# A change to a kernel

A Trainium2 kernel in Tile for eight cores. Each change is traced through the code before it is run; then its result is given, and at the end why.

## The inputs

From the reference program:

~~~python
kernel_name = 'mk_sandwich_d1_jaxref_r8_cba5d4'
~~~

The reference program's inputs, by name, type and shape, before any split over the cores:

~~~text
L0_attn_x: bfloat16 [16, 256, 256]
L0_attn_Wq_w: bfloat16 [256, 256]
L0_attn_Wdkv_w: bfloat16 [64, 256]
L0_attn_Wuk_w: bfloat16 [256, 64]
L0_attn_Wuv_w: bfloat16 [256, 64]
L0_attn_Wo_w: bfloat16 [256, 256]
L0_ffn_router_w: bfloat16 [256, 8]
L0_ffn_gate_up_w: bfloat16 [8, 256, 256]
L0_ffn_down_w: bfloat16 [8, 128, 256]
L0_ffn_shared_gate_w: bfloat16 [256, 128]
L0_ffn_shared_up_w: bfloat16 [256, 128]
L0_ffn_shared_down_w: bfloat16 [128, 256]
~~~

## The kernel

This version passes the check below. Lines that stand in the diff are not repeated here, as marked.

~~~python
import concourse.bass as bass
import concourse.tile as tile
from concourse import mybir
from contextlib import ExitStack
F32 = mybir.dt.float32
F16 = mybir.dt.float16
BF16 = mybir.dt.bfloat16
ACT = mybir.ActivationFunctionType
ALU = mybir.AluOpType
EPS = 1e-5
def input_shard_spec():
    return {"L0_attn_x": (("core_a", "core_b", "hbm"), None, None)}
def kernel(tc, ins, outs):
    nc = tc.nc
    out = outs[0]
    x_d = ins["L0_attn_x"]
    with ExitStack() as es:
        cst = es.enter_context(tc.tile_pool(name="cst", bufs=1))
        wrk = es.enter_context(tc.tile_pool(name="wrk", bufs=2))
        pss = es.enter_context(tc.tile_pool(name="pss", bufs=4, space=bass.MemoryType.PSUM))
        psc = es.enter_context(tc.tile_pool(name="psc", bufs=2, space=bass.MemoryType.PSUM))
        psy = es.enter_context(tc.tile_pool(name="psy", bufs=2, space=bass.MemoryType.PSUM))
        def bank(pool, name, dt=F32):
# ... lines 24 to 47 stand in the diff
        tri = cst.tile([128, 128], F16, name="tri")
        mhalf = cst.tile([128, 1], F32, name="mhalf")
        st_all = cst.tile([128, 16, 9], F32, name="st_all")
        zw = cst.tile([128, 512], F16, name="zw")
        nc.vector.memset(zw[:], 0.0)
        def ident(t):
            nc.vector.memset(t[:], 0.0)
            nc.gpsimd.affine_select(out=t[:], in_=t[:], compare_op=ALU.not_equal, fill=1.0, base=0, pattern=[[-1, 128]], channel_multiplier=1)
        nc.vector.memset(st_all[:], 0.0)
        nc.vector.memset(st_all[:, :, 8:9], 256.0 * EPS)
# ... lines 58 to 270 stand in the diff
~~~

## The check

Each version is built for the chip and then run in the instruction-level simulator with its race detector on. The run must end, and the outputs must be finite and agree with the reference within bounds. A version can fail by a data race, a semaphore race, a deadlock, NaN or inf, wrong values, a read of memory that it has not written, or a refusal by the build. The simulator fills memory that was never written with NaN and refuses most reads of bytes that still belong to an earlier tile. Tile gives a tile its slot at its first write; tiles of one tag take their slots in the order in which the code first writes them, while other ready work may be reordered; a deadlock over slots is found when the kernel is built.

## Change 1, to the kernel above

~~~diff
--- before.py
+++ after.py
@@ -24,24 +24,24 @@
             return pool.tile([128, 512 if dt == F32 else 1024], dt, tag="b", name=name)
         x_sb = cst.tile([128, 4, 256], BF16, name="x_sb")
         xv = x_d[:, :, :].rearrange("s (t p) c -> p (s t) c", p=128)
-        def wload(eng, name, shape, ap):
+        def wload(name, shape, ap):
             t = cst.tile(shape, BF16, name=name)
-            eng.dma_start(out=t[:], in_=ap)
+            nc.sync.dma_start(out=t[:], in_=ap)
             return t
         rows = lambda w: w[:, :].rearrange("(k p) c -> p k c", p=128)
         nc.sync.dma_start(out=x_sb[:, 0:2, :], in_=xv[:, 0:2, :])
-        wq = wload(nc.scalar, "wq", [128, 2, 256], rows(ins["L0_attn_Wq_w"]))
-        wdkv = wload(nc.sync, "wdkv", [64, 256], ins["L0_attn_Wdkv_w"][:, :])
-        wuk = wload(nc.scalar, "wuk", [128, 2, 64], rows(ins["L0_attn_Wuk_w"]))
+        wuk = wload("wuk", [128, 2, 64], rows(ins["L0_attn_Wuk_w"]))
+        wq = wload("wq", [128, 2, 256], rows(ins["L0_attn_Wq_w"]))
+        wdkv = wload("wdkv", [64, 256], ins["L0_attn_Wdkv_w"][:, :])
+        wo = wload("wo", [128, 2, 256], rows(ins["L0_attn_Wo_w"]))
+        wuv = wload("wuv", [128, 2, 64], rows(ins["L0_attn_Wuv_w"]))
         nc.sync.dma_start(out=x_sb[:, 2:4, :], in_=xv[:, 2:4, :])
-        wo = wload(nc.sync, "wo", [128, 2, 256], rows(ins["L0_attn_Wo_w"]))
-        wuv = wload(nc.sync, "wuv", [128, 2, 64], rows(ins["L0_attn_Wuv_w"]))
-        wr = wload(nc.sync, "wr", [128, 2, 8], rows(ins["L0_ffn_router_w"]))
-        wsg = wload(nc.sync, "wsg", [128, 2, 128], rows(ins["L0_ffn_shared_gate_w"]))
-        wsu = wload(nc.sync, "wsu", [128, 2, 128], rows(ins["L0_ffn_shared_up_w"]))
-        wsd = wload(nc.sync, "wsd", [128, 256], ins["L0_ffn_shared_down_w"][:, :])
-        wgu = wload(nc.sync, "wgu", [128, 8, 2, 256], ins["L0_ffn_gate_up_w"][:, :, :].rearrange("e (k p) f -> p e k f", p=128))
-        wdn = wload(nc.sync, "wdn", [128, 8, 256], ins["L0_ffn_down_w"][:, :, :].rearrange("e i d -> i e d"))
+        wr = wload("wr", [128, 2, 8], rows(ins["L0_ffn_router_w"]))
+        wsg = wload("wsg", [128, 2, 128], rows(ins["L0_ffn_shared_gate_w"]))
+        wsu = wload("wsu", [128, 2, 128], rows(ins["L0_ffn_shared_up_w"]))
+        wsd = wload("wsd", [128, 256], ins["L0_ffn_shared_down_w"][:, :])
+        wgu = wload("wgu", [128, 8, 2, 256], ins["L0_ffn_gate_up_w"][:, :, :].rearrange("e (k p) f -> p e k f", p=128))
+        wdn = wload("wdn", [128, 8, 256], ins["L0_ffn_down_w"][:, :, :].rearrange("e i d -> i e d"))
         idb = cst.tile([128, 128], BF16, name="idb")
         idh = cst.tile([128, 128], F16, name="idh")
         idf = cst.tile([128, 128], F32, name="idf")
@@ -58,213 +58,361 @@
         nc.vector.memset(mhalf[:], -0.5)
         ident(idb)
         ident(idh)
-        nc.vector.memset(tri[:], 0.0)
-        nc.gpsimd.affine_select(out=tri[:], in_=tri[:], compare_op=ALU.is_ge, fill=-60000.0, base=0, pattern=[[1, 128]], channel_multiplier=-1)
+        nc.vector.memset(tri[:], 1.0)
+        nc.gpsimd.affine_select(out=tri[:], in_=tri[:], compare_op=ALU.is_ge, fill=0.0, base=0, pattern=[[1, 128]], channel_multiplier=-1)
         ident(idf)
         ke = cst.tile([64, 2, 256], F16, name="ke")
         nc.vector.memset(ke[:], 0.0)
         v_sb = cst.tile([128, 4, 16, 17], F16, name="v_sb")
         nc.gpsimd.memset(v_sb[:, :, :, 16:17], 1.0)
         wps = bank(pss, "warm")
-        for _ in range(6):
+        for _ in range(7):
             nc.tensor.matmul(wps[:], zw[:, 0:128], zw[:], start=True, stop=True)
-        def stats(i, src, name):
+        OPS = []
+        BY = {}
+        def op(name, eng, dur, deps, fn, alloc=None, reads=(), after=(), boost=0.0):
+            o = dict(name=name, eng=eng, dur=dur, deps=list(deps), fn=fn, alloc=alloc, reads=list(reads), after=list(after), boost=boost)
+            OPS.append(o)
+            BY[name] = o
+        C = {}
+        def sb(key, shape, dt, bufs=4):
+            tag = key.split(".")[0]
+            C[key] = wrk.tile(shape, dt, tag=tag, name=tag, bufs=bufs)
+            return C[key]
+        def ps(pool, key, dt=F32):
+            C[key] = bank(pool, key.replace(".", "_"), dt)
+            return C[key]
+        def copy(eng, o, i):
+            return nc.scalar.copy(o, i) if eng == "A" else nc.vector.tensor_copy(o, i)
+        def cd(eng, cols):
+            return 0.07 + cols * (0.00083 if eng == "A" else 0.00104)
+        def pe(n, cols):
+            return n * max(cols / 1900.0, 0.04) + 0.02
+        def stats(tag, i, src, src_dep, reads=(), r_out=None, boost=0.0):
             st = st_all[:, i, :]
-            mv = wrk.tile([128, 2], F32, tag="mv_" + name, name="mv_" + name, bufs=4)
-            nc.vector.bn_stats(st[:, 0:6], src)
-            nc.vector.bn_aggr(mv[:], st)
-            r = wrk.tile([128, 1], F32, tag="r_" + name, name="r_" + name, bufs=4)
-            nc.gpsimd.tensor_tensor(r[:], mv[:, 1:2], mhalf[:], ALU.pow)
-            return mv, r
-        def wT(w, name):
-            ps = bank(pss, name + "_ps", BF16)
-            t = cst.tile([128, 2, 256], BF16, name=name)
+            op(tag + ".bn", "D", 0.335, [src_dep], lambda: nc.vector.bn_stats(st[:, 0:6], src()), reads=reads, boost=boost)
+            op(tag + ".ag", "D", 0.08, [tag + ".bn"], lambda: nc.vector.bn_aggr(sb(tag + ".mv", [128, 2], F32)[:], st), boost=boost)
+            def pw():
+                r = sb(tag + ".r", [128, 1], F32)[:] if r_out is None else r_out()
+                C[tag + ".rr"] = r
+                nc.gpsimd.tensor_tensor(r, C[tag + ".mv"][:, 1:2], mhalf[:], ALU.pow)
+            op(tag + ".pw", "G", 0.51, [tag + ".ag"], pw, boost=boost + 5)
+        ARR = {"x0": 11.05, "wuk": 11.35, "wq": 11.8, "wdkv": 12.1, "wo": 12.5, "wuv": 12.9, "x1": 13.3, "wr": 13.7, "wsh": 15.0, "wgu": 18.2, "wdn": 20}
+        wqT = cst.tile([128, 2, 256], F16, name="wqT")
+        woT = cst.tile([128, 2, 256], BF16, name="woT")
+        mk = cst.tile([128, 2, 2, 256], F16, name="mk")
+        nv = cst.tile([128, 2, 256], F16, name="nv")
+        ve = cst.tile([64, 256], F16, name="ve")
+        xhT = cst.tile([128, 4, 2, 128], F16, name="xhT")
+        qT = cst.tile([128, 4, 2, 128], F16, name="qT")
+        kT = cst.tile([128, 4, 4, 128], F16, name="kT")
+        xc = cst.tile([128, 4, 256], F32, name="xc")
+        def wT(w, t, nm, eng):
+            def f():
+                p = ps(psc, nm + "T.ps", BF16)
+                for k in range(2):
+                    for o in range(2):
+                        nc.tensor.transpose(p[:, k * 256 + o * 128 : k * 256 + o * 128 + 128], w[:, o, k * 128 : (k + 1) * 128], idb[:])
+            op(nm + "T.mm", "P", pe(4, 128), [nm], f, alloc=("psc", nm + "T.ps"))
+            op(nm + "T", eng, cd(eng, 512), [nm + "T.mm"], lambda: copy(eng, t[:], C[nm + "T.ps"][:, 0:512].rearrange("p (k o) -> p k o", k=2)), reads=[nm + "T.ps"])
+        def f_ke():
+            p = ps(pss, "ke.ps")
             for k in range(2):
-                for o in range(2):
-                    nc.tensor.transpose(ps[:, k * 256 + o * 128 : k * 256 + o * 128 + 128], w[:, o, k * 128 : (k + 1) * 128], idb[:])
-            nc.scalar.copy(t[:], ps[:, 0:512].rearrange("p (k o) -> p k o", k=2))
-            return t
-        xhT = cst.tile([128, 2, 512], F16, name="xhT")
-        xc = cst.tile([128, 4, 256], F32, name="xc")
-        mx_ = []
-        def ln1(s):
-            ps = bank(psc, "xhT_ps", F16)
-            for t in range(2):
-                tt = 2 * s + t
-                mv, r = stats(tt, x_sb[:, tt, :], "ln1")
-                mx_.append(mv)
-                xh = wrk.tile([128, 256], F16, tag="xh", name="xh")
-                nc.vector.tensor_scalar(xh[:], x_sb[:, tt, :], mv[:, 0:1], r[:], ALU.subtract, ALU.mult)
+                nc.tensor.matmul(p[0:64, 0:256], wuk[:, k, :], wq[:, k, :], start=(k == 0), stop=(k == 1))
+        def f_kec(e):
+            kv = C["ke.ps"][0:64, 0:256].rearrange("l (h e s) -> l h e s", e=2, s=16)
+            nc.scalar.copy(ke[:, e, :].rearrange("l (h e s) -> l h e s", e=2, s=16)[:, :, e, :], kv[:, :, e, :])
+        op("ke.mm", "P", 0.43, ["wuk", "wq"], f_ke, alloc=("pss", "ke.ps"))
+        for e in range(2):
+            op("ke%d" % e, "A", 0.18, ["ke.mm"], lambda e=e: f_kec(e), reads=["ke.ps"])
+        wT(wq, wqT, "wq", "A")
+        def f_mk(k):
+            nc.tensor.matmul(ps(pss, "mk%d.ps" % k)[:], wdkv[:, k * 128 : (k + 1) * 128], ke[:].rearrange("l e o -> l (e o)"), start=True, stop=True)
+        for k, eng in ((0, "A"), (1, "D")):
+            op("mk%d.mm" % k, "P", 0.4, ["ke0", "ke1", "wdkv"], lambda k=k: f_mk(k), alloc=("pss", "mk%d.ps" % k))
+            op("mk%d" % k, eng, cd(eng, 512), ["mk%d.mm" % k], lambda k=k, eng=eng: copy(eng, mk[:, k], C["mk%d.ps" % k][:].rearrange("p (e o) -> p e o", e=2)), reads=["mk%d.ps" % k])
+        wT(wo, woT, "wo", "A")
+        def f_ve():
+            p = ps(psc, "ve.ps")
+            for k in range(2):
+                nc.tensor.matmul(p[0:64, 0:256], wuv[:, k, :], woT[:, k, :], start=(k == 0), stop=(k == 1))
+        op("ve.mm", "P", pe(2, 256), ["woT", "wuv"], f_ve, alloc=("psc", "ve.ps"))
+        op("ve", "A", 0.28, ["ve.mm"], lambda: nc.scalar.copy(ve[:], C["ve.ps"][0:64, 0:256]), reads=["ve.ps"])
+        def f_nv():
+            p = ps(psc, "nv.ps")
+            for k in range(2):
+                nc.tensor.matmul(p[:, k * 256 : (k + 1) * 256], wdkv[:, k * 128 : (k + 1) * 128], ve[:], start=True, stop=True)
+        op("nv.mm", "P", pe(2, 256), ["ve"], f_nv, alloc=("psc", "nv.ps"))
+        op("nv", "A", 0.48, ["nv.mm"], lambda: nc.scalar.copy(nv[:], C["nv.ps"][:].rearrange("p (k o) -> p k o", k=2)), reads=["nv.ps"])
+        def proj(tt):
+            T = "%d" % tt
+            stats("l1." + T, tt, lambda: x_sb[:, tt, :], "x%d" % (tt // 2))
+            mv = lambda: C["l1." + T + ".mv"]
+            op("xh." + T, "D", 0.256, ["l1." + T + ".pw"], lambda: nc.vector.tensor_scalar(sb("xh." + T, [128, 256], F16)[:], x_sb[:, tt, :], mv()[:, 0:1], C["l1." + T + ".rr"], ALU.subtract, ALU.mult))
+            op("xc." + T, "G", 0.9, ["l1." + T + ".ag"], lambda: nc.gpsimd.tensor_scalar(xc[:, tt, :], x_sb[:, tt, :], mv()[:, 0:1], None, ALU.subtract), after=["l1.1.pw"] if tt < 2 else ["l1.3.pw"])
+            def f_t():
+                p = ps(psc, "xhT.ps." + T, F16)
                 for k in range(2):
-                    nc.tensor.transpose(ps[:, k * 256 + t * 128 : k * 256 + t * 128 + 128], xh[:, k * 128 : (k + 1) * 128], idh[:])
-            nc.vector.tensor_copy(xhT[:, :, s * 256 : (s + 1) * 256], ps[:, 0:512].rearrange("p (k t) -> p k t", k=2))
-            for t in range(2):
-                tt = 2 * s + t
-                nc.gpsimd.tensor_scalar(xc[:, tt, :], x_sb[:, tt, :], mx_[tt][:, 0:1], None, ALU.subtract)
-        ln1(0)
-        wqT = wT(wq, "wqT")
-        wdT = cst.tile([128, 2, 64], BF16, name="wdT")
-        ps = bank(pss, "wdT_ps", BF16)
-        for k in range(2):
-            nc.tensor.transpose(ps[:, k * 64 : k * 64 + 64], wdkv[:, k * 128 : (k + 1) * 128], idb[0:64, 0:64])
-        nc.scalar.copy(wdT[:], ps[:, 0:128].rearrange("p (k o) -> p k o", k=2))
-        ps = bank(pss, "ke_ps")
-        for k in range(2):
-            nc.tensor.matmul(ps[0:64, 0:256], wuk[:, k, :], wq[:, k, :], start=(k == 0), stop=(k == 1))
-        kv = ps[0:64, 0:256].rearrange("l (h e s) -> l h e s", e=2, s=16)
-        for e in range(2):
-            nc.scalar.copy(ke[:, e, :].rearrange("l (h e s) -> l h e s", e=2, s=16)[:, :, e, :], kv[:, :, e, :])
-        ckT = cst.tile([64, 512], F16, name="ckT")
-        qT = cst.tile([128, 2, 512], F16, name="qT")
-        kT = cst.tile([128, 2, 2, 512], F16, name="kT")
-        def proj(s):
-            ts = slice(s * 256, (s + 1) * 256)
-            ps = bank(pss, "ck_ps")
-            for k in range(2):
-                nc.tensor.matmul(ps[0:64, 0:256], wdT[:, k, :], xhT[:, k, ts], start=(k == 0), stop=(k == 1))
-            nc.vector.tensor_copy(ckT[:, ts], ps[0:64, 0:256])
-            ps = bank(pss, "q_ps")
-            for g in range(2):
+                    nc.tensor.transpose(p[:, k * 128 : k * 128 + 128], C["xh." + T][:, k * 128 : (k + 1) * 128], idh[:])
+            op("xhT.mm." + T, "P", pe(2, 128), ["xh." + T], f_t, alloc=("psc", "xhT.ps." + T))
+            op("xhT." + T, "D", 0.2, ["xhT.mm." + T], lambda: nc.vector.tensor_copy(xhT[:, tt], C["xhT.ps." + T][:, 0:256].rearrange("p (k t) -> p k t", k=2)), reads=["xhT.ps." + T])
+            def f_k():
+                p = ps(psy, "k.ps." + T)
+                for eg in range(4):
+                    e, g = eg // 2, eg % 2
+                    for k in range(2):
+                        nc.tensor.matmul(p[:, eg * 128 : (eg + 1) * 128], mk[:, k, e, g * 128 : (g + 1) * 128], xhT[:, tt, k, :], start=(k == 0), stop=(k == 1))
+            def f_q():
+                p = ps(psy, "q.ps." + T)
+                for g in range(2):
+                    for k in range(2):
+                        nc.tensor.matmul(p[:, g * 128 : (g + 1) * 128], wqT[:, k, g * 128 : (g + 1) * 128], xhT[:, tt, k, :], start=(k == 0), stop=(k == 1))
+            def f_v():
+                p = ps(psy, "v.ps." + T)
                 for k in range(2):
-                    nc.tensor.matmul(ps[:, g * 256 : (g + 1) * 256], wqT[:, k, g * 128 : (g + 1) * 128], xhT[:, k, ts], start=(k == 0), stop=(k == 1))
-            nc.scalar.copy(qT[:, :, ts], ps[:].rearrange("p (g t) -> p g t", g=2))
-            for g in range(2):
-                ps = bank(pss, "k_ps")
-                for e in range(2):
-                    nc.tensor.matmul(ps[:, e * 256 : (e + 1) * 256], ke[:, e, g * 128 : (g + 1) * 128], ckT[:, ts], start=True, stop=True)
-                if g == 0:
-                    nc.vector.tensor_copy(kT[:, :, g, ts], ps[:].rearrange("p (e t) -> p e t", e=2))
+                    nc.tensor.matmul(p[:, 0:256], xhT[:, tt, k, :], nv[:, k, :], start=(k == 0), stop=(k == 1))
+            qe = "A" if tt < 2 else "D"
+            op("k.mm." + T, "P", pe(8, 128), ["xhT." + T, "mk0", "mk1"], f_k, alloc=("psy", "k.ps." + T))
+            op("k." + T, "D", 0.6, ["k.mm." + T], lambda: nc.vector.tensor_copy(kT[:, tt], C["k.ps." + T][:].rearrange("p (e t) -> p e t", e=4)), reads=["k.ps." + T])
+            op("q.mm." + T, "P", pe(4, 128), ["xhT." + T, "wqT"], f_q, alloc=("psy", "q.ps." + T))
+            op("q." + T, qe, cd(qe, 256), ["q.mm." + T], lambda: copy(qe, qT[:, tt], C["q.ps." + T][:, 0:256].rearrange("p (g t) -> p g t", g=2)), reads=["q.ps." + T])
+            op("v.mm." + T, "P", pe(2, 256), ["xhT." + T, "nv"], f_v, alloc=("psy", "v.ps." + T))
+            op("v." + T, "D", 0.335, ["v.mm." + T], lambda: nc.vector.tensor_copy(v_sb[:, tt, :, 0:16], C["v.ps." + T][:, 0:256].rearrange("p (h d) -> p h d", d=16)), reads=["v.ps." + T])
+        for tt in range(4):
+            proj(tt)
+        last = {}
+        def attn(tt):
+            s, t = tt // 2, tt % 2
+            def f_s(kb, jp):
+                if jp == 0:
+                    C["p.%d.%d" % (tt, kb)] = wrk.tile([128, 4, 4, 128], F16, tag="p", name="p", bufs=4)
+                b = [ps(pss, "s.ps.%d.%d.%d" % (tt, kb, jp * 2 + jj)) for jj in range(2)]
+                for ge in range(4):
+                    g, e = ge // 2, ge % 2
+                    for jj in range(2):
+                        j = jp * 2 + jj
+                        r = slice(32 * j, 32 * j + 32)
+                        nc.tensor.matmul(
+                            b[jj][:, ge * 128 : ge * 128 + 128], kT[r, 2 * s + kb, e * 2 + g, :], qT[r, tt, g, :],
+                            start=True, stop=True, tile_position=(32 * j, 0), skip_group_check=True,
+                        )
+            def f_e(kb, j):
+                p = C["p.%d.%d" % (tt, kb)][:, j, :, :]
+                last["exp"] = nc.scalar.activation(p, C["s.ps.%d.%d.%d" % (tt, kb, j)][:].rearrange("p (h q) -> p h q", q=128), ACT.Exp, scale=0.25)
+            def f_m(kb, j):
+                p = C["p.%d.%d" % (tt, kb)][:, j, :, :]
+                if j % 2 == 0:
+                    nc.vector.tensor_tensor(p, p, tri[:].unsqueeze(1).broadcast_to([128, 4, 128]), ALU.mult)
                 else:
-                    nc.scalar.copy(kT[:, :, g, ts], ps[:].rearrange("p (e t) -> p e t", e=2))
-        ve = cst.tile([64, 256], F16, name="ve")
-        def vproj(s):
-            ps = bank(psc, "v_ps")
-            for t in range(2):
-                nc.tensor.matmul(ps[:, t * 256 : (t + 1) * 256], ckT[:, s * 256 + t * 128 : s * 256 + t * 128 + 128], ve[:], start=True, stop=True)
-            nc.vector.tensor_copy(v_sb[:, 2 * s : 2 * s + 2, :, 0:16], ps[:].rearrange("p (t h d) -> p t h d", t=2, d=16))
-        proj(0)
-        woT = wT(wo, "woT")
-        ps = bank(pss, "ve_ps")
-        for k in range(2):
-            nc.tensor.matmul(ps[0:64, 0:256], wuv[:, k, :], woT[:, k, :], start=(k == 0), stop=(k == 1))
-        nc.vector.tensor_copy(ve[:], ps[0:64, 0:256])
-        vproj(0)
-        last_exp = [None]
-        def attn(s, t):
-            trib = tri[:].unsqueeze(1).broadcast_to([128, 4, 128])
-            pts = []
+                    nc.gpsimd.affine_select(out=p, in_=p, compare_op=ALU.is_ge, fill=0.0, base=0, pattern=[[0, 4], [1, 128]], channel_multiplier=-1)
+            def f_av(kb, j):
+                if kb == 0 and j == 0:
+                    ps(psy, "y.ps.%d" % tt)
+                yp = C["y.ps.%d" % tt]
+                for ge in range(4):
+                    h = (ge // 2) * 8 + j * 2 + ge % 2
+                    nc.tensor.matmul(yp[:, h * 17 : h * 17 + 17], C["p.%d.%d" % (tt, kb)][:, j, ge, :], v_sb[:, 2 * s + kb, h, :], start=(kb == 0 and j == 0 and ge == 0), stop=(kb == t), skip_group_check=True)
             for kb in range(t + 1):
-                p = wrk.tile([128, 4, 4, 128], F16, tag="p%d" % kb, name="p%d" % kb)
-                pts.append(p)
-                for j in range(4):
-                    ps = bank(pss, "s_ps")
-                    if kb == t:
-                        nc.tensor.matmul(ps[:].rearrange("p (e q) -> p e q", e=4), idh[:], trib, start=True, stop=False, skip_group_check=True)
-                    r = slice(32 * j, 32 * j + 32)
-                    for ge in range(4):
-                        g, e = ge // 2, ge % 2
-                        nc.tensor.matmul(
-                            ps[:, ge * 128 : ge * 128 + 128],
-                            kT[r, e, g, s * 256 + kb * 128 : s * 256 + kb * 128 + 128],
-                            qT[r, g, s * 256 + t * 128 : s * 256 + t * 128 + 128],
-                            start=(kb != t), stop=True, tile_position=(32 * j, 0), skip_group_check=True,
-                        )
-                    last_exp[0] = nc.scalar.activation(p[:, j, :, :], ps[:].rearrange("p (h q) -> p h q", q=128), ACT.Exp, scale=0.25)
-            yp = bank(psy, "y_ps")
-            for h in range(16):
-                g, j, e = h // 8, (h % 8) // 2, h % 2
-                for kb in range(t + 1):
-                    nc.tensor.matmul(yp[:, h * 17 : h * 17 + 17], pts[kb][:, j, g * 2 + e, :], v_sb[:, 2 * s + kb, h, :], start=(kb == 0), stop=(kb == t))
-            return yp
-        wcs, x2s, wTs, pbs = {}, {}, {}, {}
-        def chain(tt, yp):
-            pv = yp[:, 0:272].rearrange("p (h d) -> p h d", d=17)
-            rc = wrk.tile([128, 16, 1], F32, tag="rc", name="rc")
-            nc.vector.reciprocal(rc[:], pv[:, :, 16:17])
-            y = wrk.tile([128, 256], F32, tag="y", name="y")
-            nc.vector.tensor_tensor(y[:].rearrange("p (h d) -> p h d", d=16), pv[:, :, 0:16], rc[:].broadcast_to([128, 16, 16]), ALU.mult)
-            mv, r2 = stats(4 + tt, y[:], "ln2")
-            nc.vector.tensor_scalar(y[:], y[:], mv[:, 0:1], None, ALU.subtract)
-            wc = wrk.tile([128, 256], F32, tag="wc", name="wc", bufs=4)
-            nc.vector.scalar_tensor_tensor(wc[:], y[:], r2[:], xc[:, tt, :], ALU.mult, ALU.add)
-            ps = bank(psc, "wT_ps")
-            for k in range(2):
-                nc.tensor.transpose(ps[:, k * 128 : k * 128 + 128], wc[:, k * 128 : (k + 1) * 128], idf[:])
-            _, r3 = stats(8 + tt, wc[:], "ln3")
-            hi = wrk.tile([128, 256], F16, tag="hi", name="hi", bufs=4)
-            nc.scalar.copy(hi[:], ps[:, 0:256])
-            lo = wrk.tile([128, 256], F16, tag="lo", name="lo")
-            nc.vector.tensor_tensor(lo[:], ps[:, 0:256], hi[:], ALU.subtract)
-            lg = bank(psc, "lg_ps")
-            n = 0
-            for k in range(2):
-                for part in (hi, lo):
-                    nc.tensor.matmul(lg[:, 0:8], part[:, k * 128 : k * 128 + 128], wr[:, k, :], start=(n == 0), stop=(n == 3))
-                    n += 1
-            r3h = wrk.tile([128, 1], F32, tag="r3h", name="r3h")
-            nc.vector.tensor_scalar(r3h[:], r3[:], 0.5, None, ALU.mult)
-            pr = wrk.tile([128, 9], F16, tag="pr", name="pr")
-            nc.vector.tensor_copy(pr[:, 8:9], r3[:])
-            th = wrk.tile([128, 8], F32, tag="th", name="th")
-            nc.scalar.activation(th[:], lg[:, 0:8], ACT.Tanh, scale=r3h[:])
-            mx = wrk.tile([128, 8], F32, tag="mx", name="mx")
-            nc.vector.max(mx[:], lg[:, 0:8])
-            nc.vector.tensor_scalar(th[:], th[:], r3h[:], r3h[:], ALU.mult, ALU.add)
-            nc.vector.scalar_tensor_tensor(pr[:, 0:8], lg[:, 0:8], mx[:, 1:2], th[:], ALU.is_ge, ALU.mult)
-            pb = wrk.tile([128, 9, 128], F16, tag="pb", name="pb", bufs=4)
-            for e0, n in ((8, 1), (0, 4), (4, 4)):
-                ps = bank(psc, "pb_ps")
-                for i in range(n):
-                    nc.tensor.matmul(ps[:, i * 128 : (i + 1) * 128], pr[:, e0 + i : e0 + i + 1].broadcast_to([128, 128]), idh[:], start=True, stop=True)
-                dst, src = pb[:, e0 : e0 + n, :], ps[:, 0 : n * 128].rearrange("p (e t) -> p e t", t=128)
-                if e0 == 4:
-                    nc.vector.tensor_copy(dst, src)
-                else:
-                    nc.scalar.copy(dst, src)
-            x2 = wrk.tile([128, 256], F32, tag="x2", name="x2", bufs=4)
-            nc.gpsimd.tensor_scalar(x2[:], wc[:], mx_[tt][:, 0:1], None, ALU.add)
-            x2s[tt], wTs[tt], pbs[tt] = x2, hi, pb
-        every = cst.tile([128, 4, 8, 256], BF16, name="every")
-        def moe(tt):
-            xs = wrk.tile([128, 9, 2, 128], F16, tag="xs", name="xs")
-            wv = wTs[tt][:].rearrange("p (k t) -> p k t", k=2).unsqueeze(1)
-            for e0, n in ((8, 1), (0, 2), (2, 2), (4, 2), (6, 2)):
-                eng = nc.gpsimd if e0 in (4, 6) else nc.vector
-                eng.tensor_tensor(xs[:, e0 : e0 + n], wv.broadcast_to([128, n, 2, 128]), pbs[tt][:, e0 : e0 + n, :].unsqueeze(2).broadcast_to([128, n, 2, 128]), ALU.mult)
-            o_ps = bank(psy, "o_ps")
-            groups = ((8,), (0, 1), (2, 3), (4, 5), (6, 7))
-            for gi, grp in enumerate(groups):
-                n = len(grp)
-                ps = bank(pss, "gu_ps")
-                for i, e in enumerate(grp):
+                for jp in range(2):
+                    N = "%d.%d.%d" % (tt, kb, jp)
+                    op("s." + N, "P", 0.4, ["k.%d" % (2 * s + kb), "q.%d" % tt], lambda kb=kb, jp=jp: f_s(kb, jp), alloc=("pss", ["s.ps.%d.%d.%d" % (tt, kb, jp * 2 + jj) for jj in range(2)]), after=[last["s"]] if "s" in last else [], boost=20)
+                    last["s"] = "s." + N
+                    for jj in range(2):
+                        j = jp * 2 + jj
+                        M = "%d.%d.%d" % (tt, kb, j)
+                        op("e." + M, "A", 0.48, ["s." + N], lambda kb=kb, j=j: f_e(kb, j), reads=["s.ps." + M], boost=20)
+                        last["e"] = "e." + M
+                        pd = "e." + M
+                        if kb == t:
+                            op("m." + M, "D" if j % 2 == 0 else "G", 0.34 if j % 2 == 0 else 0.58, [pd], lambda kb=kb, j=j: f_m(kb, j), boost=5)
+                            pd = "m." + M
+                        op("av." + M, "P", 0.14, [pd, "v.%d" % (2 * s + kb)], lambda kb=kb, j=j: f_av(kb, j), alloc=("psy", "y.ps.%d" % tt) if kb == 0 and j == 0 else None, after=["av.%d.0.0" % tt] if (kb, j) != (0, 0) else ["v.mm.%d" % min(tt + 1, 3)], boost=5)
+        for tt in range(4):
+            attn(tt)
+        def chain(tt):
+            T = "%d" % tt
+            t = tt % 2
+            pv = lambda: C["y.ps." + T][:, 0:272].rearrange("p (h d) -> p h d", d=17)
+            avs = ["av.%d.%d.%d" % (tt, kb, j) for kb in range(t + 1) for j in range(4)]
+            op("rc." + T, "D", 0.17, avs, lambda: nc.vector.reciprocal(sb("rc." + T, [128, 16, 1], F32)[:], pv()[:, :, 16:17]), reads=["y.ps." + T])
+            op("y." + T, "D", 0.34, ["rc." + T], lambda: nc.vector.tensor_tensor(sb("y." + T, [128, 256], F32)[:].rearrange("p (h d) -> p h d", d=16), pv()[:, :, 0:16], C["rc." + T][:].broadcast_to([128, 16, 16]), ALU.mult), reads=["y.ps." + T])
+            stats("l2." + T, 4 + tt, lambda: C["y." + T][:], "y." + T)
+            op("yc." + T, "D", 0.263, ["l2." + T + ".ag"], lambda: nc.vector.tensor_scalar(C["y." + T][:], C["y." + T][:], C["l2." + T + ".mv"][:, 0:1], None, ALU.subtract))
+            op("wc." + T, "D", 0.4, ["yc." + T, "l2." + T + ".pw", "xc." + T], lambda: nc.vector.scalar_tensor_tensor(sb("wc." + T, [128, 256], F32)[:], C["y." + T][:], C["l2." + T + ".rr"], xc[:, tt, :], ALU.mult, ALU.add))
+            def f_t():
+                p = ps(psc, "wcT.ps." + T)
+                for k in range(2):
+                    nc.tensor.transpose(p[:, k * 128 : k * 128 + 128], C["wc." + T][:, k * 128 : (k + 1) * 128], idf[:])
+            op("wcT." + T, "P", 0.45, ["wc." + T], f_t, alloc=("psc", "wcT.ps." + T))
+            def r_out():
+                return sb("pr." + T, [128, 9], F32)[:, 8:9]
+            stats("l3." + T, 8 + tt, lambda: C["wc." + T][:], "wc." + T, r_out=r_out)
+            op("r3h." + T, "G", 0.1, ["l3." + T + ".pw"], lambda: nc.gpsimd.tensor_scalar(sb("r3h." + T, [128, 1], F32)[:], C["pr." + T][:, 8:9], 0.5, None, ALU.mult))
+            op("hi." + T, "A", 0.27, ["wcT." + T], lambda: nc.scalar.copy(sb("hi." + T, [128, 256], F16)[:], C["wcT.ps." + T][:, 0:256]), reads=["wcT.ps." + T])
+            op("lo." + T, "D", 0.34, ["hi." + T], lambda: nc.vector.tensor_tensor(sb("lo." + T, [128, 256], F16)[:], C["wcT.ps." + T][:, 0:256], C["hi." + T][:], ALU.subtract), reads=["wcT.ps." + T])
+            def f_lg():
+                lg = ps(psc, "lg.ps." + T)
+                n = 0
+                for part in (C["hi." + T], C["lo." + T]):
+                    for k in range(2):
+                        nc.tensor.matmul(lg[:, 0:8], part[:, k * 128 : k * 128 + 128], wr[:, k, :], start=(n == 0), stop=(n == 3))
+                        n += 1
+            op("lg." + T, "P", 0.25, ["hi." + T, "lo." + T, "wr"], f_lg, alloc=("psc", "lg.ps." + T))
+            lg = lambda: C["lg.ps." + T][:, 0:8]
+            op("th." + T, "A", 0.15, ["lg." + T, "r3h." + T], lambda: nc.scalar.activation(sb("th." + T, [128, 8], F32)[:], lg(), ACT.Tanh, scale=C["r3h." + T][:]), reads=["lg.ps." + T])
+            op("mx." + T, "D", 0.07, ["lg." + T], lambda: nc.vector.max(sb("mx." + T, [128, 8], F32)[:], lg()), reads=["lg.ps." + T])
+            op("tg." + T, "D", 0.19, ["th." + T], lambda: nc.vector.tensor_scalar(C["th." + T][:], C["th." + T][:], C["r3h." + T][:], C["r3h." + T][:], ALU.mult, ALU.add))
+            op("pr." + T, "D", 0.14, ["tg." + T, "mx." + T], lambda: nc.vector.scalar_tensor_tensor(C["pr." + T][:, 0:8], lg(), C["mx." + T][:, 1:2], C["th." + T][:], ALU.is_ge, ALU.mult), reads=["lg.ps." + T])
+            def f_dg(e0, n):
+                if e0 == 8:
+                    C["dg." + T] = wrk.tile([128, 9, 128], F16, tag="dg", name="dg", bufs=4)
+                nc.gpsimd.affine_select(out=C["dg." + T][:, e0 : e0 + n, :], in_=C["pr." + T][:, e0 : e0 + n].unsqueeze(2).broadcast_to([128, n, 128]), compare_op=ALU.is_equal, fill=0.0, base=0, pattern=[[0, n], [-1, 128]], channel_multiplier=1)
+            op("dg8." + T, "G", 0.25, ["l3." + T + ".pw"], lambda: f_dg(8, 1))
+            op("dg0." + T, "G", 0.55, ["pr." + T, "dg8." + T], lambda: f_dg(0, 4))
+            op("dg4." + T, "G", 0.55, ["pr." + T, "dg8." + T], lambda: f_dg(4, 4))
+            op("x2." + T, "G", 0.9, ["wc." + T], lambda: nc.gpsimd.tensor_scalar(sb("x2." + T, [128, 256], F32)[:], C["wc." + T][:], C["l1." + T + ".mv"][:, 0:1], None, ALU.add), boost=-9)
+        for tt in range(4):
+            chain(tt)
+        groups = ((8,), (0, 1), (2, 3), (4, 5), (6, 7))
+        def moe(tt, gi):
+            grp = groups[gi]
+            n = len(grp)
+            T = "%d" % tt
+            G = "%d.%d" % (tt, gi)
+            def f_gu():
+                hi = C["hi." + T]
+                p = ps(pss, "gu.ps." + G)
+                if gi == 0:
                     for half in range(2):
                         for k in range(2):
-                            w = (wsg, wsu)[half][:, k, :] if e == 8 else wgu[:, e, k, half * 128 : half * 128 + 128]
-                            nc.tensor.matmul(ps[:, (i * 2 + half) * 128 : (i * 2 + half) * 128 + 128], w, xs[:, e, k, :], start=(k == 0), stop=(k == 1))
-                gv = ps[:, 0 : n * 256].rearrange("p (i h t) -> p i h t", h=2, t=128)
-                sl = wrk.tile([128, 2, 128], F16, tag="sl", name="sl", bufs=3)
-                a = nc.scalar.activation(sl[:, 0:n, :], gv[:, :, 0, :], ACT.Silu)
-                tc.add_manual_dep(a.ins, last_exp[0].ins.name, mybir.DependencyInfo(mybir.DependencyClass.NoSync, mybir.DependencyReason.DATA), reason="table")
-                h = wrk.tile([128, 2, 128], F16, tag="h", name="h", bufs=3)
-                nc.vector.tensor_tensor(h[:, 0:n, :], gv[:, :, 1, :], sl[:, 0:n, :], ALU.mult)
+                            nc.tensor.matmul(p[:, half * 128 : half * 128 + 128], hi[:, k * 128 : k * 128 + 128], (wsg, wsu)[half][:, k, :], start=(k == 0), stop=(k == 1))
+                else:
+                    for k in range(2):
+                        nc.tensor.matmul(p[:], hi[:, k * 128 : k * 128 + 128], wgu[:, grp[0] : grp[0] + 2, k, :], start=(k == 0), stop=(k == 1))
+            op("gu." + G, "P", pe(2, 512) if n == 2 else pe(4, 128), ["hi." + T, "wgu"], f_gu, alloc=("pss", "gu.ps." + G), after=[last["s"]])
+            def f_sl(i):
+                if i == 0:
+                    C["sl." + G] = wrk.tile([128, 2, 128], F16, tag="sl", name="sl", bufs=4)
+                e = grp[i]
+                a = nc.scalar.activation(C["sl." + G][:, i, :], C["gu.ps." + G][:, i * 256 : i * 256 + 128], ACT.Silu, scale=C["pr." + T][:, e : e + 1])
+                tc.add_manual_dep(a.ins, last["exp"].ins.name, mybir.DependencyInfo(mybir.DependencyClass.NoSync, mybir.DependencyReason.DATA), reason="table")
+            pd = "l3." + T + ".pw" if gi == 0 else "pr." + T
+            for i in range(n):
+                op("sl%d." % i + G, "A", 0.25, ["gu." + G, pd], lambda i=i: f_sl(i), reads=["gu.ps." + G], after=[last["e"]] + (["sl0." + G] if i else []))
+            def f_h():
+                gv = C["gu.ps." + G][:, 0 : n * 256].rearrange("p (i h t) -> p i h t", h=2, t=128)
+                nc.vector.tensor_tensor(sb("h." + G, [128, 2, 128], F16)[:, 0:n, :], gv[:, :, 1, :], C["sl." + G][:, 0:n, :], ALU.mult)
+            op("h." + G, "D", 0.07 + n * 0.135, ["sl%d." % i + G for i in range(n)], f_h, reads=["gu.ps." + G])
+            def f_hT():
+                p = ps(psc, "hT.ps." + G)
                 for i, e in enumerate(grp):
-                    nc.tensor.matmul(o_ps[:, 0:256], h[:, i, :], wsd[:] if e == 8 else wdn[:, e, :], start=(gi == 0), stop=(e == 7))
-            mv, r = stats(12 + tt, o_ps[:, 0:256], "ln4")
-            oc = wrk.tile([128, 256], F32, tag="oc", name="oc")
-            nc.vector.tensor_scalar(oc[:], o_ps[:, 0:256], mv[:, 0:1], None, ALU.subtract)
-            ob = wrk.tile([128, 256], BF16, tag="ob", name="ob", bufs=4)
-            nc.vector.scalar_tensor_tensor(ob[:], oc[:], r[:], x2s[tt][:], ALU.mult, ALU.add)
-            return ob
+                    nc.tensor.matmul(p[:, i * 128 : i * 128 + 128], C["h." + G][:, i, :], C["dg." + T][:, e, :], start=True, stop=True)
+            op("hT.mm." + G, "P", pe(n, 128), ["h." + G, ["dg8.", "dg0.", "dg0.", "dg4.", "dg4."][gi] + T], f_hT, alloc=("psc", "hT.ps." + G))
+            he = "D" if gi == 2 else "A"
+            def f_hc():
+                copy(he, sb("hT." + G, [128, 2, 128], F16)[:, 0:n, :], C["hT.ps." + G][:, 0 : n * 128].rearrange("p (i t) -> p i t", t=128))
+            op("hT." + G, he, cd(he, n * 128), ["hT.mm." + G], f_hc, reads=["hT.ps." + G])
+            def f_dn():
+                if gi == 0:
+                    ps(psy, "o.ps." + T)
+                for i, e in enumerate(grp):
+                    nc.tensor.matmul(C["o.ps." + T][:, 0:256], C["hT." + G][:, i, :], wsd[:] if e == 8 else wdn[:, e, :], start=(gi == 0), stop=(e == 7))
+            op("dn." + G, "P", pe(n, 256), ["hT." + G, "wdn"], f_dn, alloc=("psy", "o.ps." + T) if gi == 0 else None, after=["dn.%d.%d" % (tt, gi - 1)] if gi else [])
+        for tt in range(4):
+            for gi in range(5):
+                moe(tt, gi)
+        every = cst.tile([128, 4, 8, 256], BF16, name="every")
         ov = out[:, :, :].rearrange("(r s) (t p) c -> s t p r c", s=2, p=128)
-        chain(0, attn(0, 0))
-        ln1(1)
-        proj(1)
-        vproj(1)
-        for tt in (1, 2, 3):
-            chain(tt, attn(tt // 2, tt % 2))
+        H = {}
+        def fin(tt):
+            T = "%d" % tt
+            o = lambda: C["o.ps." + T][:, 0:256]
+            stats("l4." + T, 12 + tt, o, "dn.%d.4" % tt, reads=["o.ps." + T])
+            op("oc." + T, "D", 0.39, ["l4." + T + ".ag"], lambda: nc.vector.tensor_scalar(sb("oc." + T, [128, 256], F32)[:], o(), C["l4." + T + ".mv"][:, 0:1], None, ALU.subtract), reads=["o.ps." + T])
+            op("ob." + T, "D", 0.39, ["oc." + T, "l4." + T + ".pw", "x2." + T], lambda: nc.vector.scalar_tensor_tensor(sb("ob." + T, [128, 256], BF16)[:], C["oc." + T][:], C["l4." + T + ".rr"], C["x2." + T][:], ALU.mult, ALU.add))
+            def f_send():
+                cc = H["cc"]
+                inc = cc.remote_dma_broadcast_einops(every[:, tt], C["ob." + T][:], remote_sem=cc.sems[tt], repeat="R p f -> S p R f")
+                cc.wait_inc(cc.sems[tt], inc, acquire=[every[:, tt]])
+                nc.sync.dma_start(out=ov[tt // 2, tt % 2], in_=every[:, tt])
+            op("send." + T, "G", 0.1, ["ob." + T], f_send, boost=50)
+        for tt in range(4):
+            fin(tt)
+        def schedule():
+            n = len(OPS)
+            idx = {o["name"]: i for i, o in enumerate(OPS)}
+            readers = {}
+            for o in OPS:
+                for b in o["reads"]:
+                    readers.setdefault(b, []).append(idx[o["name"]])
+            succ = [[] for _ in OPS]
+            for i, o in enumerate(OPS):
+                for d in o["deps"] + o["after"]:
+                    if d in idx:
+                        succ[idx[d]].append(i)
+            tail = [None] * n
+            def longest(i):
+                if tail[i] is None:
+                    tail[i] = OPS[i]["dur"] + 0.1 + max([longest(k) for k in succ[i]], default=0.0)
+                return tail[i]
+            prio = [longest(i) + OPS[i]["boost"] for i in range(n)]
+            end = [None] * n
+            free = {"P": 12.2, "A": 11.0, "D": 10.1, "G": 11.1}
+            rings = {"pss": ([["warm"]], 4), "psc": ([], 2), "psy": ([], 2)}
+            left = set(range(n))
+            order = []
+            def ready(i):
+                o = OPS[i]
+                t = 0.0
+                for d in o["deps"]:
+                    if d in ARR:
+                        t = max(t, ARR[d])
+                        continue
+                    k = idx[d]
+                    if end[k] is None:
+                        return None
+                    t = max(t, end[k] + (0.14 if OPS[k]["eng"] != o["eng"] else 0.05))
+                for d in o["after"]:
+                    if end[idx[d]] is None:
+                        return None
+                    t = max(t, end[idx[d]] - (OPS[idx[d]]["dur"]))
+                if o["alloc"]:
+                    got, size = rings[o["alloc"][0]]
+                    keys = o["alloc"][1] if isinstance(o["alloc"][1], list) else [o["alloc"][1]]
+                    for m in range(len(keys)):
+                        pos = len(got) + m - size
+                        if pos >= len(got):
+                            return None
+                        if pos >= 0:
+                            for rd in readers.get(got[pos] if isinstance(got[pos], str) else "", []):
+                                if end[rd] is None:
+                                    return None
+                                t = max(t, end[rd] + 0.14)
+                return t
+            while left:
+                best = {}
+                for i in left:
+                    t = ready(i)
+                    if t is None:
+                        continue
+                    e = OPS[i]["eng"]
+                    best.setdefault(e, []).append((max(t, free[e]), i))
+                assert best, [OPS[i]["name"] for i in left]
+                e = min(best, key=lambda e: min(best[e])[0])
+                t0 = min(best[e])[0]
+                st, i = max((c for c in best[e] if c[0] <= t0 + 0.12), key=lambda c: prio[c[1]])
+                left.discard(i)
+                end[i] = st + OPS[i]["dur"]
+                free[e] = end[i]
+                if OPS[i]["alloc"]:
+                    k = OPS[i]["alloc"][1]
+                    rings[OPS[i]["alloc"][0]][0].extend(k if isinstance(k, list) else [k])
+                order.append((st, len(order), i))
+            return [(st, OPS[i]) for st, _, i in sorted(order)]
+        plan = schedule()
         with tc.collective(replica_groups=[list(range(8))], shared_outs=[every[:]], sems=4) as ccx:
-            for tt in range(4):
-                ob = moe(tt)
-                inc = ccx.remote_dma_broadcast_einops(every[:, tt], ob[:], remote_sem=ccx.sems[tt], repeat="R p f -> S p R f")
-                ccx.wait_inc(ccx.sems[tt], inc, acquire=[every[:, tt]])
-                nc.sync.dma_start(out=ov[tt // 2, tt % 2], in_=every[:, tt])
+            H["cc"] = ccx
+            ET = mybir.EngineType
+            with tc.manual_schedule(engines={ET.PE, ET.Activation, ET.DVE, ET.Pool}):
+                for _, o in plan:
+                    o["fn"]()
~~~

### Trace

1. Hunks.
 - Hunk 1: `wload` drops its engine argument, so every weight load is issued on `nc.sync` in a new order. The tiles are the same.
 - Hunk 2a: `tri` becomes a 1/0 mask and there are 7 warm matmuls.
 - Hunk 2b: an op list with `op`, `sb`, `ps` and `copy` replaces direct emission. `sb` takes its pool tag from the key, 4 bufs in `wrk`.
 - Hunk 2c: weights are folded (`mk`, `nv`). `xhT`, `qT` and `kT` are laid out per tile. Banks come from pss (4), psc (2) and psy (2).
 - Hunk 2d: attention with pairs of score banks and a multiplicative mask; then the router chain, a diagonal matrix `dg`, the experts and `fin`.
 - Hunk 2e: `schedule()` fixes a start order, and the functions run under `manual_schedule` for PE, Activation, DVE and Pool.

2. Loads. Each `cst` tile has its own name and one writer before its readers. Order on one queue is not relied upon, because Tile derives the waits. Closed by `nc.sync.dma_start(out=t[:], in_=ap)`.

3. Mask. `tri` holds 1 where q - k >= 0 and 0 elsewhere. For even j, `nc.vector.tensor_tensor(p, p, tri..., ALU.mult)` zeroes future keys after Exp. For odd j, `affine_select` with `pattern=[[0, 4], [1, 128]], channel_multiplier=-1` does the same on SBUF data, which Pool may touch. Exp without the mask stays finite for ordinary scores. The masks agree.

4. Scores. `f_s` writes `b[0]` and `b[1]`, two separate pss tiles, with rows 32j. Different row tiles into one bank would collide on this chip (the Trainium skill, PSUM page). Here j = 0 and j = 1 have distinct tiles, and j = 2, 3 take two more. Each 128-column block is one start/stop matmul. No shared bank is found.

5. The y accumulation. Only (kb, j, ge) = (0, 0, 0) has `start`; the other heads are disjoint columns and find their bits clear, so they overwrite first and add for kb = 1. The list `after=["av.%d.0.0" % tt]` names op `av.tt.0.0`, which is the (kb 0, j 0) op, so it is planned earlier on PE. Matmuls complete in program order. Sums are right.

6. Folded algebra. `mk[:, k, e]` is wdkv-slice transposed times `ke`, contraction 64; `kT` is mk transposed times xhT over k = 0, 1. `nv` is wdkv-transposed times `ve`, and `v` is xhT-transposed times nv. Shapes are 128x512 and 128x256, each within a bank. Consistent with the removed ckT path.

7. Experts. `gu` uses `hi` as stationary, so tokens become rows; the router gate appears as a per-row `scale` in Silu, and again as the diagonal `dg` that also transposes `h`. r3 sits in `pr[:, 8:9]` for the shared expert. `pr` is written first by `l3.T.pw`, and `th` and `tg` read `r3h` after it. Operands are F32 scalars, legal. Column 8 is written by Pool before `dg8` reads it.

8. Now the tags. `tag = key.split(".")[0]` and `bufs=4`. What keys go through it? `stats("l1." + T, ...)` calls `sb(tag + ".mv", [128, 2], F32)` with key `l1.0.mv`, and `sb(tag + ".r", [128, 1], F32)` with key `l1.0.r`. Both give tag `l1`. The removed code had `mv_ln1` and `r_ln1`, four slots each; now eight tiles share four slots. Does that bite?

9. Lifetimes under tag `l1`. `r` of tile T is last read by `xh.T`. `mv` of tile T is read by `xh.T`, by `xc.T`, and by `x2.T`: `C["l1." + T + ".mv"][:, 0:1]`. `x2.T` is a Pool op that depends on `wc.T`, hence on attention of tile T. So mv0 lives until x2.0, mv1 until x2.1, and so on.

10. Count at `l1.3.pw`, tile 3 being the last. Suppose slots are reused as soon as any is free, the most generous case. mv0, r0, mv1, r1 fill four. After xh.0 and xh.1, r0 and r1 are free; mv2 and mv3 or r2 take them. By the time r3 is wanted, mv0, mv1, mv2, mv3 are all live: four slots, no room for r3 until some `x2` has run. If mv2 and mv3 are written before r2, r2 is already stuck. With strict rotation mv2 would wait for mv0 even earlier.

11. Could an `x2` precede `l1.3.pw` on Pool? Follow the planner. x1 arrives at 13.3. PE is free at 12.2; ke.mm takes 0.43, ke0 and ke1 0.18 each on A, mk0.mm and mk1.mm 0.4 each, then the copies: mk is ready near 14.7. k.0 is near 16. Then s.0, four exps of 0.48, masks, av, rc.0, y.0, l2.0 (bn, ag, pw), yc.0, wc.0: x2.0 cannot start before about 20. DVE is mostly idle between 13.3 and 14.7, so l1.2.bn and l1.3.bn go there; Pool has xc.0 and xc.1 at 0.9 each, and l1.3.pw carries boost 5 while x2 carries -9. l1.3.pw is planned near 15 to 16, x2.0 near 20.

12. Is the planner aware of wrk slots? `ready` checks only `rings` for pss, psc and psy; nothing counts `wrk` tiles. So the plan keeps l1.3.pw (or l1.2.pw) in front of x2.0 on Pool. With `manual_schedule` naming Pool, the fixed order means the write of r3 waits for a slot released by x2.0, which sits behind it in the same queue. The Trainium skill gives Pool a strict FIFO queue. The cycle closes.

13. Other tags, briefly. `l2` mixes mv and r too, but both are released by yc/wc of their own tile. `l3` has only four mv tiles. `p` has six tiles in four slots, released by av. `hT`, `h`, `sl` rotate with their own readers. `pr`, `x2`, `hi`, `dg` have four tiles each. The ring model covers PSUM. None compares with step 12.

14. Weighing. Numerics and PSUM use look sound as printed; the tag `l1` needs five live tiles in four slots, on every slot policy, and the releasing instruction follows the waiter on one engine. The forecast is a slot deadlock found when the kernel is built, before any value is computed.

Verdict before the run: it deadlocks (chance of passing: 6 in 100).

### Result

The version deadlocked.

~~~text
concourse.bass_interp.DeadlockException: Deadlock detected!
Tile l1_253 (needed by I-254, InstBNStatsAggregate from kernel.py::94) is waiting for a slot of tag 'l1' (without tag= or offset=, a tile's tag is its name) of pool 'wrk' (bufs=4); all of that tag's slots are held by l1_187, l1_192, l1_222, l1_235.
If the tiles on a line above must be live at the same time, raise bufs= for their tag or give some of them another tag.
Core 0, ins I-257, InstTensorScalarPtr from kernel.py::151 deadlocked waiting for instruction I-254, InstBNStatsAggregate from kernel.py::94 to start in instruction I-257
Core 0, ins I-259, InstTensorTensor from kernel.py::98 deadlocked waiting for instruction I-254, InstBNStatsAggregate from kernel.py::94 to complete in instruction I-259
Core 0, ins I-265, InstTensorCopy from kernel.py::176 deadlocked waiting for instruction I-257, InstTensorScalarPtr from kernel.py::151 to start in instruction I-265
Core 0, ins I-266, InstTensorScalarPtr from kernel.py::152 deadlocked waiting for instruction I-259, InstTensorTensor from kernel.py::98 to start in instruction I-266
Core 0, ins I-268, InstMatmult from kernel.py::156 deadlocked waiting for instruction I-257, InstTensorScalarPtr from kernel.py::151 to complete in instruction I-268
Core 0, ins I-269, InstMatmult from kernel.py::156 deadlocked waiting for instruction I-257, InstTensorScalarPtr from kernel.py::151 to complete in instruction I-269
Core 0, ins I-269, InstMatmult from kernel.py::156 deadlocked waiting for instruction I-268, InstMatmult from kernel.py::156 to start in instruction I-269
Core 0, ins I-272, InstMatmult from kernel.py::138 deadlocked waiting for instruction I-268, InstMatmult from kernel.py::156 to start in instruction I-272
Core 0, ins I-272, InstMatmult from kernel.py::138 deadlocked waiting for instruction I-269, InstMatmult from kernel.py::156 to start in instruction I-272
Core 0, ins I-273, InstMatmult from kernel.py::138 deadlocked waiting for instr
~~~

## Trying a fix

Steps 8 to 12 found this. The message puts the wait at an `mv` write: `l1_253`, for I-254 (`InstBNStatsAggregate`), with l1_187, l1_192, l1_222 and l1_235 holding all four slots. The repair must supply eight; the shared default also covers `l2`, `l4` and `h`. `p`, also unplanned, gets six.

~~~diff
--- before.py
+++ after.py
@@ -76,5 +76,5 @@
             BY[name] = o
         C = {}
-        def sb(key, shape, dt, bufs=4):
+        def sb(key, shape, dt, bufs=8):
             tag = key.split(".")[0]
             C[key] = wrk.tile(shape, dt, tag=tag, name=tag, bufs=bufs)
@@ -186,5 +186,5 @@
             def f_s(kb, jp):
                 if jp == 0:
-                    C["p.%d.%d" % (tt, kb)] = wrk.tile([128, 4, 4, 128], F16, tag="p", name="p", bufs=4)
+                    C["p.%d.%d" % (tt, kb)] = wrk.tile([128, 4, 4, 128], F16, tag="p", name="p", bufs=6)
                 b = [ps(pss, "s.ps.%d.%d.%d" % (tt, kb, jp * 2 + jj)) for jj in range(2)]
                 for ge in range(4):
~~~

Tag `l1` has four `mv` and four `r` tiles, so eight slots need no reuse; the six `p` tiles need none either. The `sb` tags grow to roughly 75 KiB per partition, and the whole stays well under 208 KiB. Tags `h` and `hT` still rotate 20 tiles, over eight slots, and `sl` over four. The remaining risk is a cycle there, or a numerical or PSUM fault that the build failure hid. Chance of passing: 80 in 100.

The patched version deadlocked.

~~~text
concourse.bass_interp.DeadlockException: Deadlock detected!
Tile h_899 (needed by I-900, InstTensorTensor from kernel.py::304) is waiting for a slot of tag 'h' (without tag= or offset=, a tile's tag is its name) of pool 'wrk' (bufs=8); all of that tag's slots are held by h_809, h_817, h_841, h_850, h_858, h_868, h_887, h_893.
Tile gu_ps_3_3_916 (needed by I-917, InstMatmult from kernel.py::291) is waiting for a slot of tag 'b' of pool 'pss' (bufs=4); all of that tag's slots are held by gu_ps_0_3_907, gu_ps_2_3_910, gu_ps_3_0_882, gu_ps_3_2_853.
If the tiles on a line above must be live at the same time, raise bufs= for their tag or give some of them another tag.
Core 0, ins I-904, InstTensorTensor from kernel.py::304 deadlocked waiting for instruction I-900, InstTensorTensor from kernel.py::304 to start in instruction I-904
[cut]
~~~

### A second try, on top of the first

The `l1` fault is gone, and one that it hid shows: the first patch fell short on `h`. `h_899`, written by I-900 at line 304, finds eight `h` tiles live. The four `gu.ps` banks that I-917 waits for are also released by `f_h`, so that wait is likely a consequence. `moe` makes 4 x 5 = 20 `h` tiles, each released only by its `hT.mm`, which also needs `dg` and one of two psc banks, while `schedule()` lets `f_h` run ahead without counting them. The same holds for `hT`, released by `dn`, whose o.ps needs one of two psy banks. The repair must supply a slot per tile: 20 for both tags. `sl` stays at four, since `f_h` releases it together with its counted bank. The message is cut.

~~~diff
--- before.py
+++ after.py
@@ -302,5 +302,5 @@
             def f_h():
                 gv = C["gu.ps." + G][:, 0 : n * 256].rearrange("p (i h t) -> p i h t", h=2, t=128)
-                nc.vector.tensor_tensor(sb("h." + G, [128, 2, 128], F16)[:, 0:n, :], gv[:, :, 1, :], C["sl." + G][:, 0:n, :], ALU.mult)
+                nc.vector.tensor_tensor(sb("h." + G, [128, 2, 128], F16, bufs=20)[:, 0:n, :], gv[:, :, 1, :], C["sl." + G][:, 0:n, :], ALU.mult)
             op("h." + G, "D", 0.07 + n * 0.135, ["sl%d." % i + G for i in range(n)], f_h, reads=["gu.ps." + G])
             def f_hT():
@@ -311,5 +311,5 @@
             he = "D" if gi == 2 else "A"
             def f_hc():
-                copy(he, sb("hT." + G, [128, 2, 128], F16)[:, 0:n, :], C["hT.ps." + G][:, 0 : n * 128].rearrange("p (i t) -> p i t", t=128))
+                copy(he, sb("hT." + G, [128, 2, 128], F16, bufs=20)[:, 0:n, :], C["hT.ps." + G][:, 0 : n * 128].rearrange("p (i t) -> p i t", t=128))
             op("hT." + G, he, cd(he, n * 128), ["hT.mm." + G], f_hc, reads=["hT.ps." + G])
             def f_dn():
~~~

With 20 slots each, no `h` or `hT` write waits for a release, and every other `sb` tag has at most eight tiles for eight slots. Only `sl` and the PSUM banks still rotate, and the planner's rings bound both. The two tags grow by 24 slots of 512 bytes, 12 KiB per partition, which should fit. Values have not been checked yet, so a numerical fault could still show. Chance of passing: 82 in 100.

The patched version passed the check.

The last run confirms that the build finishes and the outputs agree; the patched version was not run on a chip. The patch cures both shortages, adds no order, and gives up only SBUF space. The `p` and `hT` counts were never tested alone. Eight and 20 were enough, but no run shows that a repair "must supply" them. The default of eight applied to `h` too in the first patch, but was too few there, as that patch's run showed. The "roughly 75 KiB" is nearer 60. `ready` could count `wrk` tiles instead.

## Why change 1 failed

The rule comes from the check and the messages: a tile needs a free slot of its tag at its first write. Under `manual_schedule` no op that would free a slot can move ahead of a waiting write on its engine, and `ready` counts PSUM banks only. Before the change, `tag="mv_" + name` and `tag="r_" + name` had four slots each for four tiles.

The second fault follows the same rule. The bank ring holds back `gu`, but `f_h` itself frees the `gu.ps` bank, so the ring does not bound how many `h` tiles wait for their `hT.mm`. That op also needs a `dg` part from Pool and a psc bank, so the plan let more than eight `h` tiles be live. The earlier `moe` wrote `h` with `bufs=3`, had its down matmul read `h` directly with no `dg` or `hT` between, and had no fixed engine order.

On a chip. The build stops while the instructions are being ordered, so no program exists and nothing reaches a chip.

The trace in hindsight. The forecast of a slot deadlock was right. Steps 8 to 10 hold: one tag, eight tiles, four slots, mv held until `x2`. The cycle named was not the one reported.

Step 12, "the write of r3 waits for a slot released by x2.0", is false as the stop reported: the waiter is a `bn_aggr`, writing an mv on Vector. The queued `xh` behind it fits a plan in which mv0, mv1, mv2 and r2 (likely) hold the slots while tile 3's mv waits. The message does not name the holders' roles, and the r3 shortage would come only afterwards. Step 14 repeats the error with "the releasing instruction follows the waiter on one engine": `x2` is on Pool, and the reported waiter is on Vector.

Step 2's "one writer" is false for `x_sb`, which two loads fill in disjoint halves; the stop does not turn on it.

Step 13 is false for `h`. "`hT`, `h`, `sl` rotate with their own readers" names who frees a slot, but not how many tiles the plan lets live at once. With eight slots `h` still ran out.

Step 11's times are rough estimates, not a recount of the planner. The patched version passed, which bears out the mask, PSUM and numerics of steps 3 to 7 for the check's inputs.

To carry over. When a helper derives pool tags from keys under a fixed engine order, list every tile that lands on each tag with its last reader, and count how many the plan lets live at once. Then check that no write needing a slot stands, directly or through other engines, ahead of the op that frees it. A planner that counts PSUM banks says nothing of SBUF slots that outlive those banks.
